# A change to a kernel

A Trainium2 kernel in raw Bass for eight cores. Each change is traced through the code before it is run; then its result is given, and at the end why.

## The inputs

From the reference program:

~~~python
kernel_name = 'mk_prb_d1_jaxref_1024_3732dc'
def setup_inputs(seed: int = 0):
    np.random.seed(seed)
    _w = jnp.asarray
    def _L0_attn_setup():
        import jax, jax.numpy as jnp
        import numpy as np
        B, T, D, H = (4, 2048, 1024, 16)
        HD = D // H
        def l2_norm(x, eps=1e-12):
            return x / jnp.maximum(jnp.linalg.norm(x, axis=-1, keepdims=True), eps)
        key = jax.random.key(seed)
        ks = jax.random.split(key, 11)
        std = 0.02
        w = lambda k, shape: jax.random.normal(k, shape, jnp.float32) * std
        return dict(x=jax.random.normal(ks[0], (B, T, D), jnp.float32), Wq=w(ks[1], (D, D)), Wk=w(ks[2], (D, D)), Wv=w(ks[3], (D, D)), Wgamma=w(ks[4], (D, H)), Wf1=w(ks[5], (D, HD)), Wf2=w(ks[6], (HD, D)), Wog1=w(ks[7], (D, HD)), Wog2=w(ks[8], (HD, D)), norm_w=jnp.ones((D,), jnp.float32), Wo=w(ks[9], (D, D)))
    _L0_attn_in = _L0_attn_setup()
    def _L0_ffn_setup():
        import jax, jax.numpy as jnp
        import numpy as np
        D_IN, D_HID = (1024, 4096)
        def _ternary(key, shape):
            return jax.random.randint(key, shape, -1, 2).astype(jnp.float32)
        def _tlin(x, w, s):
            return jnp.einsum('bsi,oi->bso', x, w) * s
        key = jax.random.key(seed)
        ks = jax.random.split(key, 12)
        inv = lambda fan: 1.0 / np.sqrt(fan).astype(np.float32)
        return {'x': jax.random.normal(ks[0], (4, 2048, D_IN), dtype=jnp.float32), 'w1_w': _ternary(ks[1], (D_HID, D_IN)), 'w1_s': jax.random.uniform(ks[2], (D_HID,), dtype=jnp.float32) * inv(D_IN), 'w2_w': _ternary(ks[3], (D_HID, D_IN)), 'w2_s': jax.random.uniform(ks[4], (D_HID,), dtype=jnp.float32) * inv(D_IN), 'h1_w': _ternary(ks[5], (D_HID, D_HID)), 'h1_s': jax.random.uniform(ks[6], (D_HID,), dtype=jnp.float32) * inv(D_HID), 'h2_w': _ternary(ks[7], (D_HID, D_HID)), 'h2_s': jax.random.uniform(ks[8], (D_HID,), dtype=jnp.float32) * inv(D_HID), 'w3_w': _ternary(ks[9], (D_IN, D_HID)), 'w3_s': jax.random.uniform(ks[10], (D_IN,), dtype=jnp.float32) * inv(D_HID)}
    _L0_ffn_in = _L0_ffn_setup()
    _d = {
        "L0_attn_x": _L0_attn_in["x"],
        "L0_attn_Wq": _L0_attn_in["Wq"],
        "L0_attn_Wk": _L0_attn_in["Wk"],
        "L0_attn_Wv": _L0_attn_in["Wv"],
        "L0_attn_Wgamma": _L0_attn_in["Wgamma"],
        "L0_attn_Wf1": _L0_attn_in["Wf1"],
        "L0_attn_Wf2": _L0_attn_in["Wf2"],
        "L0_attn_Wog1": _L0_attn_in["Wog1"],
        "L0_attn_Wog2": _L0_attn_in["Wog2"],
        "L0_attn_norm_w": _L0_attn_in["norm_w"],
        "L0_attn_Wo": _L0_attn_in["Wo"],
        "L0_ffn_w1_w": _L0_ffn_in["w1_w"],
        "L0_ffn_w1_s": _L0_ffn_in["w1_s"],
        "L0_ffn_w2_w": _L0_ffn_in["w2_w"],
        "L0_ffn_w2_s": _L0_ffn_in["w2_s"],
        "L0_ffn_h1_w": _L0_ffn_in["h1_w"],
        "L0_ffn_h1_s": _L0_ffn_in["h1_s"],
        "L0_ffn_h2_w": _L0_ffn_in["h2_w"],
        "L0_ffn_h2_s": _L0_ffn_in["h2_s"],
        "L0_ffn_w3_w": _L0_ffn_in["w3_w"],
        "L0_ffn_w3_s": _L0_ffn_in["w3_s"],
    }
    _x0 = _d["L0_attn_x"]
    _d["L0_attn_x"] = jax.random.normal(jax.random.fold_in(jax.random.key(seed), 1), (8, 4096, 1024), dtype=_x0.dtype)
    del _x0
    return _d
~~~

## The kernel

This version passes the check below. Parts that the changes do not touch are left out, as marked.

~~~python
import numpy as np
import ml_dtypes
import concourse.bass as bass
import concourse.mybir as mybir
from concourse.bass_utils import run_bass_kernel_spmd
from contextlib import ExitStack
BF16 = mybir.dt.bfloat16
F32 = mybir.dt.float32
AF = mybir.ActivationFunctionType
ALU = mybir.AluOpType
AX = mybir.AxisListType
BND = ml_dtypes.bfloat16
T, D, NH, HD, CH = 4096, 1024, 16, 64, 64
BT = 1024
NB = T // BT
NT = T // 128
SBK = 16
def _tile_ocp(w):
    din, dout = w.shape
    dc, oc = din // 128, dout // 128
    return np.ascontiguousarray(
        w.reshape(dc, 128, oc, 128).transpose(2, 1, 0, 3).reshape(oc, 128, dc * 128))
def host_prepare(inputs):
    g = lambda n: np.ascontiguousarray(np.asarray(inputs[n], dtype=np.float32))
    cm = {}
# ... lines 26 to 32 left out
    for nm, k in (("s1", "L0_ffn_w1_s"), ("s2", "L0_ffn_w2_s"),
                  ("sh1", "L0_ffn_h1_s"), ("sh2", "L0_ffn_h2_s"),
                  ("s3", "L0_ffn_w3_s")):
        cm[nm] = np.ascontiguousarray(g(k).reshape(-1, 128).T)
    by_half = np.arange(1024).reshape(8, 2, 64).transpose(1, 0, 2).reshape(-1)
    for nm, k in (("wq", "L0_attn_Wq"), ("wk", "L0_attn_Wk")):
        cm[nm] = np.ascontiguousarray(g(k).reshape(8, 128, 1024))
# ... lines 40 to 44 left out
    f1og1 = np.concatenate([g("L0_attn_Wf1"), g("L0_attn_Wog1")], axis=1)
    cm["f1og1"] = np.ascontiguousarray(f1og1.reshape(8, 128, 128).transpose(1, 0, 2).reshape(128, 1024))
    cm["f2og2"] = np.ascontiguousarray(np.concatenate([g("L0_attn_Wf2"), g("L0_attn_Wog2")[:, by_half]], axis=0))
    cm["actc"] = np.tile(np.array([[1e-5, 1.0, 4e-5, 0.0]], np.float32), (128, 1))
    su = np.triu(np.ones((CH, CH), np.float32), 1)
    iu = np.triu(np.ones((CH, CH), np.float32), 0)
    cm["mask"] = np.ascontiguousarray(
        np.concatenate([np.concatenate([su, iu], 1)] * 2, 0)).astype(BND)
    lc = np.zeros((128, 128), np.float32)
    lc[0:64, 0:64] = iu
# ... lines 55 to 63 stand in the diff
def declare_io(nc):
    d = {}
    def di(name, shape, dtype, kind="ExternalInput"):
        d[name] = nc.dram_tensor(name, list(shape), dtype, kind=kind).ap()
    di("x", (T, D), F32)
    di("xT", (D, T), F32)
    for nm in ("wq", "wk", "wv"):
# ... lines 71 to 76 left out
    di("h2t", (32, 128, 4096), F32)
    di("w3t", (8, 128, 4096), F32)
    di("wot", (8, 128, 1024), F32)
    for nm, n in (("s1", 32), ("s2", 32), ("sh1", 32), ("sh2", 32), ("s3", 8), ("nw", 8)):
        di(nm, (128, n), F32)
    di("actc", (128, 4), F32)
# ... lines 83 to 89 stand in the diff
        di(nm, (32, 128, T), BF16, kind="Internal")
    di("pd", (64, 2, 64, 8, 64), BF16, kind="Internal")
    for nm in ("nd", "ed"):
        di(nm, (64, 16, 64, 64), BF16, kind="Internal")
    di("fmd", (NT, 128, 2048), BF16, kind="Internal")
    di("vd", (64, 2, 64, 512), BF16, kind="Internal")
# ... lines 96 to 101 left out
    for tk in range(NT):
# ... lines 103 to 109 left out
def build_program():
    nc = bass.Bass("TRN2", target_bir_lowering=False)
    io = declare_io(nc)
    stack = ExitStack()
    PRE, PLACE, TAIL = unit_places()
# ... lines 115 to 117 left out
    def sem(name):
        return stack.enter_context(nc.semaphore("s_" + name))
    def sem2(name):
        return [sem(name + "0"), sem(name + "1")]
    def sem3(name):
        return [sem(name + "0"), sem(name + "1"), sem(name + "2")]
    def sem4(name):
        return [sem(name + "%d" % i) for i in range(4)]
    def sb(name, shape, dtype, st):
        return st.enter_context(nc.sbuf_tensor(name, shape, dtype))
    with stack:
        lcum = sb("c_lcum", [128, 128], BF16, stack)
# ... lines 130 to 136 stand in the diff
        sh1c = sb("c_sh1", [128, 32], F32, stack)
        sh2c = sb("c_sh2", [128, 32], F32, stack)
        s3c = sb("c_s3", [128, 8], F32, stack)
        nwc = sb("c_nw", [128, 8], F32, stack)
        f2og2 = sb("c_f2og2", [128, 1024], BF16, stack)
# ... lines 142 to 148 stand in the diff
        b45 = stack.enter_context(nc.psum_tensor("b45", [128, 1024], F32))
        b67 = stack.enter_context(nc.psum_tensor("b67", [128, 1024], F32))
        with ExitStack() as st:
# ... lines 152 to 154 left out
            pack = [sb("pack%d" % i, [128, 3072], BF16, st) for i in range(2)]
            gkb = sb("gkb", [128, 1024], BF16, st)
            em = sb("em", [128, 1024], BF16, st)
# ... lines 158 to 165 stand in the diff
            kt = [sb("kt%d" % i, [128, 1024], BF16, st) for i in range(2)]
            wqkv = sb("wqkv", [128, 3, 8, 1024], BF16, st)
            xn0 = sb("xn0", [128, 8, BT], BF16, st)
            xn = [xn0, sb("xn1", [128, 8, BT], BF16, st)]
            fm = [sb("fm%d" % i, [128, 24, 128], BF16, st) for i in range(2)]
# ... lines 171 to 176 stand in the diff
            tg = sb("tg", [128, 16], F32, st)
            gp = sb("gp", [128, 16], F32, st)
            ss = sb("ss", [128, 16], F32, st)
            rn = sb("rn", [128, 16], F32, st)
        HB = [sb("HB%d" % i, [128, 32 * BT], BF16, stack) for i in range(2)]
# ... lines 182 to 206 left out
        xy = [hst[0][:].bitcast(F32), hst[1][:].bitcast(F32), xy2[:], f2og2[:].bitcast(F32)]
        hds = (io["hd1"], io["hd2"], io["hd3"])
        E_STORES = 8 * SBK
        s_const, s_pw, s_wqkv = sem("const"), sem("pw"), sem3("wqkv")
# ... lines 211 to 217 stand in the diff
        s_gm, s_ga, s_gp, s_v, s_vc, s_vs = (
            sem("gm"), sem("ga"), sem("gp"), sem("v"), sem("vc"), sem2("vs"))
        s_gk, s_abs, s_ez, s_ln1, s_mn, s_gkb = (
            sem("gk"), sem("abs"), sem("ez"), sem("ln1"), sem("mn"), sem("gkb"))
# ... lines 222 to 232 stand in the diff
            sem("ma"), sem("m1"), sem("B"), sem("um"), sem("U"), sem("ku"), sem("pu"), sem("sa"), sem("S"),
            sem2("gmv"), sem("kt"))
        s_og, s_th, s_g, s_gb, s_gv, s_gl, s_gr, s_on, s_os = (
            sem("og"), sem("th"), sem("g"), sem("gb"), sem("gv"), sem("gl"), sem("gr"), sem("on"), sem("os"))
        s_wo, s_wn, s_ol = sem("wo"), sem("wn"), sem3("ol")
        s_fF, s_fW, s_fx, s_y1, s_y, s_ys = (
            sem("fF"), sem("fW"), sem4("fx"), sem("y1"), sem("y"), sem4("ys"))
# ... lines 240 to 242 left out
        def pe_unit(e, nu, both=True):
            b, u = nu // 64, nu % 64
            oc, ts = unit_ot(nu)
            slot, bk = nu // 4, nu % 2
# ... lines 247 to 256 left out
            for dc in range(8):
                mm = e.matmul(dn01[:, bk * 512:bk * 512 + 512], r[:, w + dc * 128:w + dc * 128 + 128],
# ... lines 259 to 263 left out
        def pe_unit_b(e, nu):
            b, u = nu // 64, nu % 64
            oc, ts = unit_ot(nu)
            bk = nu % 2
# ... lines 268 to 271 left out
            for dc in range(8):
                mm = e.matmul(b23[:, bk * 512:bk * 512 + 512], r[:, w + dc * 128:w + dc * 128 + 128],
                              xn[b % 2][:, dc, ts * 512:ts * 512 + 512], start=(dc == 0), stop=(dc == 7))
            mm.then_inc(s_l1b, 1)
        def pe_proj(e, tk, kind):
            b, c0 = tk // 8, (tk % 8) * 128
            for hf in range(2):
                for dc in range(8):
                    mm = e.matmul(b45[:, hf * 512:hf * 512 + 512], xn[b % 2][:, dc, c0:c0 + 128],
                                  wqkv[:, kind, dc, hf * 512:hf * 512 + 512], start=(dc == 0), stop=(dc == 7))
            return mm
        def pe_xnt(e, j):
            P = b45 if j >= 8 or j % 2 == 0 else b67
            e.wait_ge(s_xnm, j + 1)
            if 2 <= j < 8:
                e.wait_ge(s_xe, j - 1)
            for dc in range(8):
                mm = e.matmul(P[:, dc * 128:dc * 128 + 128], xnt_of(j)[:, dc * 128:dc * 128 + 128], ident[:],
                              start=True, stop=True)
            mm.then_inc(s_xT, 1)
        def pe_pack(e, tk, kind):
            if kind == 0:
                e.wait_ge(s_kb, tk + 1)
            if kind == 1:
                e.wait_ge(s_fk, tk + 1)
                e.wait_ge(s_ab, tk + 1)
            if kind == 2:
                e.wait_ge(s_fa, tk + 1)
                e.wait_ge(s_pk, tk + 1)
            for p in range(8):
                m = kind * 1024 + p * 128
# ... lines 303 to 312 stand in the diff
            F = fm[tk % 2]
            for pl in range(4):
                p = half * 4 + pl
                for hp in range(2):
                    r0 = hp * 64
                    o0 = hp * 512 + pl * 128
                    for c in range(2):
                        mm = e.matmul(b67[c * 64:c * 64 + 64, o0:o0 + 128], F[r0:r0 + 64, p, c * 64:c * 64 + 64],
                                      F[r0:r0 + 64, 8 + p:24:8, c * 64:c * 64 + 64],
                                      start=True, stop=True, tile_position=(r0, c * 64), skip_group_check=True)
            mm.then_inc(s_ap, 1)
        def tensor_p1(e):
            e.wait_ge(s_id, SBK)
            for j in range(4):
                pe_xnt(e, j)
            for nu in PRE[0:2]:
                pe_unit(e, nu)
            for j in range(4, 8):
# ... lines 331 to 337 stand in the diff
                    e.wait_ge(s_xe, 8 * (b + 1))
                if tk:
                    e.wait_ge(s_ep, tk)
# ... lines 341 to 346 left out
                if tk % 4 == 0:
                    if tk == 0:
                        e.wait_ge(s_pw, 3 * SBK)
                    for dc in range(8):
                        mm = e.matmul(b67[:, 0:512], f1og1[:, dc * 128:dc * 128 + 128],
                                      xn[b % 2][:, dc, c0:c0 + 512], start=(dc == 0), stop=(dc == 7))
                    mm.then_inc(s_z, 1)
                for dc in range(8):
# ... lines 355 to 368 stand in the diff
                    e.wait_ge(s_wqkv[1], 8 * SBK)
                pe_proj(e, tk, 1).then_inc(s_k, 1)
# ... lines 371 to 386 left out
                for hf in range(2):
                    mm = e.matmul(b45[:, hf * 512:hf * 512 + 512], zog[0:64, tk * 128:tk * 128 + 128],
# ... lines 389 to 406 left out
                e.wait_ge(s_gkb, tk + 1)
                if tk + 8 < NT:
                    e.wait_ge(s_xe, tk + 9)
                for hf in range(2):
                    mm = e.matmul(b45[:, hf * 512:hf * 512 + 512], lcum[:], gkb[:, hf * 512:hf * 512 + 512],
                                  start=True, stop=True)
                mm.then_inc(s_c1, 1)
                if tk:
                    e.wait_ge(s_ape, 2 * tk)
                else:
                    e.wait_ge(s_ga, 1)
                for hf in range(2):
                    mm = e.matmul(b67[:, hf * 512:hf * 512 + 512], lcum2[:], gkb[:, hf * 512:hf * 512 + 512],
                                  start=True, stop=True)
                mm.then_inc(s_c2, 1)
                for nu in PLACE[tk, 6]:
                    pe_unit(e, nu)
            for k, nu in enumerate(TAIL):
# ... lines 425 to 433 stand in the diff
                if k == 4:
                    pe_pack(e, NT - 1, 2)
                if k == 5:
                    e.wait_ge(s_fq, NT)
                    pe_ap(e, NT - 1, 0)
# ... lines 439 to 444 stand in the diff
            slot, n, bk = 64 + Gd // 2, k * 4 + blk, Gd % 2
            if half == 0:
                if ts == 0:
                    e.wait_ge(s_wl[slot % 3], SBK * (slot // 3 + 1))
                if G % 64 == 0:
                    e.wait_ge(s_hl[n % 2], 32 * SBK * (n // 2 + 1))
                if Gd < 2:
                    e.wait_ge(s_l1t, 256)
                else:
                    e.wait_ge(s_hg, Gd - 1)
            for dc in range(half * 16, half * 16 + 16):
                mm = e.matmul(dn01[:, bk * 512:bk * 512 + 512], ring[slot % 3][:, dc * 128:dc * 128 + 128],
                              HB[(n + 1) % 2][:, dc * BT + ts * 512:dc * BT + ts * 512 + 512],
                              start=(dc == 0), stop=(dc == 31))
            if half == 1:
                mm.then_inc(s_hm, 1)
# ... lines 461 to 464 left out
        def pe_chain(e, c, pos):
            tk, cp = c // 2, c % 2
            tb = tk % 2
            if pos == 0:
# ... lines 469 to 476 left out
                for p in range(8):
                    for hp in range(2):
# ... lines 479 to 483 left out
                        mm = e.matmul(b23[o0:o0 + 64, 512 + p * 64:512 + p * 64 + 64],
                                      fmr[tb][r0:r0 + 64, 8 + p, cp * 64:cp * 64 + 64], Sst[r0:r0 + 64, p * 64:p * 64 + 64],
                                      start=(p == 0), stop=False, tile_position=(r0, o0), skip_group_check=True)
                mm.then_inc(s_m1, 1)
            if pos == 2:
                e.wait_ge(s_B, c + 1)
                if c == 0:
                    e.wait_ge(s_em, NT)
                    e.wait_ge(s_ep, NT)
                else:
                    e.wait_ge(s_U, c)
                for p in range(8):
                    for hp in range(2):
                        r0 = hp * 64
                        mm = e.matmul(b45[r0:r0 + 64, p * 64:p * 64 + 64], er[tb][r0:r0 + 64, cp, p, :],
                                      Bsb[r0:r0 + 64, p * 64:p * 64 + 64],
                                      start=True, stop=True, tile_position=(r0, r0), skip_group_check=True)
                mm.then_inc(s_um, 1)
# ... lines 502 to 508 stand in the diff
                        o0 = 64 - r0
                        e.matmul(b67[r0:r0 + 64, p * 64:p * 64 + 64], kr[tb][r0:r0 + 64, cp, p * 64:p * 64 + 64],
                                 Usb[r0:r0 + 64, p * 64:p * 64 + 64],
                                 start=True, stop=True, tile_position=(r0, r0), skip_group_check=True)
                        mm = e.matmul(b23[o0:o0 + 64, 512 + p * 64:512 + p * 64 + 64], pr[tb][r0:r0 + 64, cp, p, :],
                                      Usb[r0:r0 + 64, p * 64:p * 64 + 64],
                                      start=False, stop=True, tile_position=(r0, o0), skip_group_check=True)
                mm.then_inc(s_pu, 1)
                if c:
                    e.wait_ge(s_th, c)
                for hp in range(2):
                    o0 = 64 - hp * 64
                    mm = e.matmul(b45[o0:o0 + 64, 512:1024], zog[64:128, c * 64:c * 64 + 64],
                                  f2og2[64:128, hp * 512:hp * 512 + 512],
                                  start=True, stop=True, tile_position=(64, o0), skip_group_check=True)
                mm.then_inc(s_og, 1)
        def pe_ot(e, tk, hf):
# ... lines 526 to 529 left out
            for i in range(4):
                m = hf * 512 + i * 128
                mm = e.matmul(b67[:, 512 + i * 128:640 + i * 128], gt[tk % 2][:, m:m + 128], ident[:],
# ... lines 533 to 546 left out
        def tensor_p4(e):
# ... lines 548 to 551 left out
            for m in range(32):
                blk, oc = m // 8, m % 8
# ... lines 554 to 556 left out
                if oc == 0:
                    e.wait_ge(s_hl[n % 2], 32 * SBK * (n // 2 + 1))
                for ts in range(2):
                    if m >= 2:
                        e.wait_ge(s_y, 2 * (m - 2) + ts + 1)
                    for dc in range(32):
                        mm = e.matmul(pf[:, ts * 512:ts * 512 + 512], ring[slot % 3][:, dc * 128:dc * 128 + 128],
                                      HB[(n + 1) % 2][:, dc * BT + ts * 512:dc * BT + ts * 512 + 512],
                                      start=(dc == 0), stop=(dc == 31))
                    mm.then_inc(s_fF, 1)
                if m == 0:
                    e.wait_ge(s_wn, 8)
                for ts in range(2):
# ... lines 570 to 572 left out
                    for dc in range(8):
                        mm = e.matmul(pw[:, ts * 512:ts * 512 + 512], wo[:, oc, dc * 128:dc * 128 + 128],
                                      oln[hh % 3][:, dc, :], start=(dc == 0), stop=(dc == 7))
                    mm.then_inc(s_fW, 1)
            for s in s_ys:
# ... lines 578 to 590 stand in the diff
                e.wait_ge(s_mv, j)
            e.bn_stats(st6[:, 0:6], x[:, 0:512]).then_inc(s_bn, 1)
            e.bn_stats(st6[:, 6:12], x[:, 512:1024]).then_inc(s_bn, 1)
            e.wait_ge(s_bn, 2 * (j + 1))
            if j >= 2:
                e.wait_ge(s_xnm, j - 1)
            e.bn_aggr(mv[:, (j % 2) * 2:(j % 2) * 2 + 2], st6[:]).then_inc(s_mv, 1)
        def dve_ln_norm(e, j):
# ... lines 599 to 602 left out
            e.tensor_scalar(xnt_of(j)[:], xb_of(j)[:], mv[:, (j % 2) * 2:(j % 2) * 2 + 1],
                            rst[:, j % 2:j % 2 + 1], op0=ALU.subtract, op1=ALU.mult).then_inc(s_xnm, 1)
        def dve_unit(e, nu):
            oc, ts = unit_ot(nu)
# ... lines 607 to 615 stand in the diff
            e.wait_ge(s_ap, n + 1)
            if half == 0 and tk:
                e.wait_ge(s_ns, 12 * SBK * tk)
            e.tensor_tensor(npt[:, half].rearrange("p a h t -> p h a t"),
                            b67[:].rearrange("p (h a t) -> p h a t", h=8, a=2),
                            mask[:].rearrange("p (a t) -> p a t", a=2).unsqueeze(1).broadcast_to((128, 8, 2, 64)),
                            op=ALU.mult).then_inc(s_ape, 1)
        def dve_fm(e, tk, kind):
            pb = tk % 2
            e.wait_ge(s_pT, 3 * tk + kind + 1)
            if kind == 2 and tk >= 2:
                e.wait_ge(s_fs[pb], SBK * (tk // 2))
            e.tensor_copy(fm[pb][:, kind * 8:kind * 8 + 8, :].rearrange("p a b -> p (a b)"),
                          b67[:]).then_inc(s_fk if kind == 0 else s_fq, 1)
        def vector_p1(e):
            for j in range(9):
                if j < 8:
# ... lines 633 to 644 stand in the diff
                if j < NT:
                    dve_ln_stats(e, j)
                for nu in PLACE[tk, 0]:
                    dve_unit(e, nu)
# ... lines 649 to 653 left out
                e.reduce_sum(ss[:], h16(ksq[:]), axis=AX.X).then_inc(s_ss, 1)
# ... lines 655 to 660 left out
                if tk:
                    e.wait_ge(s_eg, tk)
# ... lines 663 to 799 left out
        def vector_p4(e):
# ... lines 801 to 805 left out
            for n in range(64):
                m, ts = n // 2, n % 2
                oc = m % 8
# ... lines 809 to 816 left out
                e.tensor_tensor(b, b, pw[:, ts * 512:ts * 512 + 512], op=ALU.add).then_inc(s_y, 1)
        def act_rstd(e, j):
            r = rst[:, j % 2:j % 2 + 1]
            e.wait_ge(s_mv, j + 1)
            e.activation(r, mv[:, (j % 2) * 2 + 1:(j % 2) * 2 + 2], AF.Ln, bias=actc[:, 0:1]).then_inc(s_lnr, 1)
            e.wait_ge(s_lnr, j + 1)
            e.activation(r, r, AF.Exp, scale=-0.5).then_inc(s_rs, 1)
        def act_xe(e, j):
            P = b45 if j >= 8 or j % 2 == 0 else b67
# ... lines 826 to 835 stand in the diff
            if tk >= 2:
                e.wait_ge(s_fs[pb], SBK * (tk // 2))
            e.copy(fm[pb][:, 8:16, :].rearrange("p a b -> p (a b)"), b67[:]).then_inc(s_fa, 1)
        def act_unit(e, nu):
            oc, bk = unit_ot(nu)[0], nu % 2
            e.wait_ge(s_l1a, nu + 1)
            if nu >= 2:
                e.wait_ge(s_l1h, nu - 1)
# ... lines 844 to 870 stand in the diff
                e.wait_ge(s_q, tk + 1)
                if tk >= 2:
                    e.wait_ge(s_pk, tk - 1)
                e.activation(qb[pb][:], b45[:], AF.Silu).then_inc(s_qa, 1)
                if tk % 4 == 0:
                    e.wait_ge(s_z, tk // 4 + 1)
# ... lines 877 to 887 stand in the diff
                if tk >= 2:
                    e.wait_ge(s_kn, tk - 1)
                e.activation(kb[pb][:], b45[:], AF.Silu).then_inc(s_ka, 1)
# ... lines 891 to 896 stand in the diff
                if tk:
                    act_fa(e, tk - 1)
                for nu in PLACE[tk, 2]:
                    act_unit(e, nu)
                e.wait_ge(s_gk, tk + 1)
                if tk:
                    e.wait_ge(s_gkb, tk)
                e.activation(za[:], b45[:], AF.Abs).then_inc(s_abs, 1)
                e.wait_ge(s_abs, tk + 1)
                e.activation(za[:], za[:], AF.Exp, scale=-1.0).then_inc(s_ez, 1)
                e.wait_ge(s_ez, tk + 1)
                e.activation(za[:], za[:], AF.Ln, bias=actc[:, 1:2]).then_inc(s_ln1, 1)
# ... lines 909 to 911 left out
                if tk:
                    e.wait_ge(s_kn, tk)
# ... lines 914 to 920 left out
                for k in (4, 5):
                    for nu in PLACE[tk, k]:
                        act_unit(e, nu)
# ... lines 924 to 929 stand in the diff
                e.activation(em[:], b45[:], AF.Exp, scale=-1.0).then_inc(s_em, 1)
                e.wait_ge(s_c2, tk + 1)
                if tk:
                    e.wait_ge(s_ab, tk)
                e.activation(ea[:], b67[:], AF.Exp).then_inc(s_ea, 1)
                for nu in PLACE[tk, 6]:
                    act_unit(e, nu)
            for k, nu in enumerate(TAIL):
                if k == 0:
                    e.wait_ge(s_v, NT)
# ... lines 940 to 962 stand in the diff
                if Gd % 2:
                    act_hstore(e, Gd)
                J, ts = Gd // 2, Gd % 2
                g, q = J // 14, J % 14
                if g < 8 and q in (11, 12):
# ... lines 968 to 970 left out
                    e.copy(N[:, c:c + 1024], E[:, c:c + 1024]).then_inc(s_e16, 1)
        def act_chain(e, c, pos):
            tk, cp = c // 2, c % 2
            if pos == 2:
                e.wait_ge(s_um, c + 1)
                e.copy(Usb[:], b45[:, 0:512]).then_inc(s_U, 1)
# ... lines 977 to 1007 left out
        def slot_free(e, n):
# ... lines 1009 to 1013 left out
            elif m < 320:
                e.wait_ge(s_hm, 2 * (m - 63))
            else:
                e.wait_ge(s_fF, 2 * (m - 319))
        def slot_load(e, n):
# ... lines 1019 to 1025 left out
            else:
                src = io["w3t"][(n - 320) % 8]
            e.dma_start(out=ring[n % 3][:], in_=src).then_inc(s_wl[n % 3], SBK)
        def gpsimd_all(e):
            slot_load(e, 0)
# ... lines 1031 to 1038 stand in the diff
            e.dma_start(out=wgam[:], in_=io["wgam"][:]).then_inc(s_pw, SBK)
            e.wait_ge(s_xnm, 8)
            for kind, nm in enumerate(("wq", "wk", "wv")):
                for dc in range(8):
                    e.dma_start(out=wqkv[:, kind, dc, :], in_=io[nm][dc]).then_inc(s_wqkv[kind], SBK)
                for n in ((3,), (4,), (5,))[kind]:
                    slot_load(e, n)
            for n in range(6, 352):
# ... lines 1047 to 1049 left out
                if 311 <= n < 319:
                    e.dma_start(out=wo[:, n - 311, :], in_=io["wot"][n - 311]).then_inc(s_wo, SBK)
                slot_load(e, n)
# ... lines 1053 to 1065 stand in the diff
                    e.wait_ge(s_fF, 16 * (n - 9))
            for dc in range(d0, d1):
                e.dma_start(out=HB[(n + 1) % 2][:, dc * BT:dc * BT + BT],
                            in_=hds[k][dc, :, blk * BT:blk * BT + BT]).then_inc(s_hl[n % 2], SBK)
# ... lines 1070 to 1073 left out
        def sp_xload(e, j):
            e.wait_ge(s_xnm, j - 1)
            e.dma_start(out=xb[j % 2][:], in_=io["x"][j * 128:j * 128 + 128, :]).then_inc(s_xl[j % 2], SBK)
        def sp_kd(e, tk):
            pb = tk % 2
            e.wait_ge(s_kt, tk + 1)
# ... lines 1080 to 1085 stand in the diff
            e.wait_ge(s_fq, tk + 1)
            e.dma_start(out=io["fmd"][tk], in_=fm[pb][:, 8:24, :].rearrange("p a b -> p (a b)")).then_inc(s_fs[pb], SBK)
        def sp_npt(e, tk):
            e.wait_ge(s_ape, 2 * (tk + 1))
            for c in range(2):
                for hf in range(2):
                    e.dma_start(out=io["pd"][2 * tk + c, :, :, hf * 4:hf * 4 + 4, :].rearrange("h s p t -> s h (p t)"),
                                in_=npt[c * 64:c * 64 + 64, hf, 1].rearrange("s (h p) t -> s h (p t)", h=2)
                                ).then_inc(s_ns, SBK)
                    for hp in range(2):
                        u = hp * 8 + hf * 4
# ... lines 1097 to 1103 stand in the diff
            sp_xload(e, 9)
            sp_units(e, PRE)
            for tk in range(NT):
                pb, j = tk % 2, tk + 10
# ... lines 1108 to 1113 stand in the diff
                e.wait_ge(s_vc, tk + 1)
                for c in range(2):
                    e.dma_start(out=io["vd"][2 * tk + c].rearrange("h s w -> s h w"),
# ... lines 1117 to 1122 left out
                    sp_npt(e, tk - 1)
                for k in (5, 6):
# ... lines 1125 to 1137 stand in the diff
                        e.wait_ge(s, v)
        def sp_nload(e, g):
            if g:
                e.wait_ge(s_es, SBK * g)
            e.dma_start(out=N[:], in_=io["nd"][8 * g:8 * g + 8].rearrange("c u s t -> (c u) (s t)")).then_inc(s_nl, SBK)
        def sp_estore(e, g):
            e.wait_ge(s_e16, 4 * (g + 1))
            e.dma_start(out=io["ed"][8 * g:8 * g + 8].rearrange("c u s t -> (c u) (s t)"), in_=N[:]).then_inc(s_es, SBK)
        def sp_records(e, tk):
# ... lines 1147 to 1150 left out
            for dst, src in ((fmr[tb][:].rearrange("p a b -> p (a b)"), io["fmd"][tk]),
# ... lines 1152 to 1155 left out
                e.dma_start(out=dst, in_=src).then_inc(s_rr[tb], SBK)
            for c in range(2):
                for hp in range(2):
                    e.dma_start(out=er[tb][hp * 64:hp * 64 + 64, c],
                                in_=io["ed"][2 * tk + c, hp * 8:hp * 8 + 8].rearrange("p s t -> s p t")
                                ).then_inc(s_rr[tb], SBK)
        def sync_p2(e):
            e.wait_ge(s_l1b, 256)
# ... lines 1164 to 1170 stand in the diff
                    sp_nload(e, g)
                if oc < 16:
                    dma_hload(e, blk + 1, 2 * oc, 2 * oc + 2)
# ... lines 1174 to 1179 left out
        def sync_p3(e):
            for h in range(512):
# ... lines 1182 to 1187 left out
                J = h // 4
                blk, oc = J // 32, J % 32
# ... lines 1190 to 1216 left out
        def sp_fx(e, n):
            m, ts = n // 2, n % 2
            blk, oc = m // 8, m % 8
            if n >= 4:
                e.wait_ge(s_ys[n % 4], SBK * (n // 4))
# ... lines 1222 to 1229 stand in the diff
                m, ts = n // 2, n % 2
                blk, oc = m // 8, m % 8
                d = 4 * (n % 16)
                if blk < 3 and d < 32:
                    dma_hload(e, 9 + blk, d, d + 4)
# ... lines 1235 to 1241 left out
                e.dma_start(out=io["y"][oc, :, t0:t0 + 512], in_=xy[n % 4]).then_inc(s_ys[n % 4], SBK)
# ... lines 1243 to 1272 left out
def kernel(**inputs):
    cm, xs = host_prepare(inputs)
# ... lines 1275 to 1287 left out
~~~

## The check

Each version is built for the chip and then run in the instruction-level simulator with its race detector on. The run must end, and the outputs must be finite and agree with the reference within bounds. A version can fail by a data race, a semaphore race, a deadlock, NaN or inf, wrong values, a read of memory that it has not written, or a refusal by the build. The simulator fills memory that was never written with NaN and refuses most reads of bytes that still belong to an earlier tile.

## Change 1, to the kernel above

~~~diff
--- before.py
+++ after.py
@@ -55,9 +55,6 @@
     lc[64:128, 64:128] = iu
     cm["lcum"] = lc.astype(BND)
     cm["ident"] = np.eye(128).astype(BND)
-    sel = np.zeros((128, 2), np.float32)
-    sel[63, 0] = sel[127, 1] = 1.0
-    cm["sel"] = sel.astype(BND)
     cm["lcum2"] = (lc + np.eye(128, dtype=np.float32)).astype(BND)
     xs = [np.ascontiguousarray(np.asarray(inputs["L0_attn_x"][b], np.float32)) for b in range(8)]
     return cm, xs
@@ -83,7 +80,6 @@
     di("mask", (128, 128), BF16)
     di("lcum", (128, 128), BF16)
     di("ident", (128, 128), BF16)
-    di("sel", (128, 2), BF16)
     di("lcum2", (128, 128), BF16)
     di("y", (8, 128, T), F32, kind="ExternalOutput")
     for nm in ("hd1", "hd2", "hd3"):
@@ -130,7 +126,6 @@
         lcum2 = sb("c_lcum2", [128, 128], BF16, stack)
         mask = sb("c_mask", [128, 128], BF16, stack)
         ident = sb("c_ident", [128, 128], BF16, stack)
-        sel = sb("c_sel", [128, 2], BF16, stack)
         actc = sb("c_actc", [128, 4], F32, stack)
         s1c = sb("c_s1", [128, 32], F32, stack)
         s2c = sb("c_s2", [128, 32], F32, stack)
@@ -142,7 +137,7 @@
         zog = sb("zog", [128, T], BF16, stack)
         dec = sb("dec", [128, 64, 8], BF16, stack)
         tsl = [sb("tsl%d" % i, [128, 512], BF16, stack) for i in range(2)]
-        hst = [sb("hst%d" % i, [128, BT], BF16, stack) for i in range(2)]
+        hst = [sb("hst%d" % i, [128, BT], BF16, stack) for i in range(3)]
         ring = [sb("ring%d" % i, [128, 4096], BF16, stack) for i in range(3)]
         dn01 = stack.enter_context(nc.psum_tensor("dn01", [128, 1024], F32))
         b23 = stack.enter_context(nc.psum_tensor("b23", [128, 1024], F32))
@@ -158,8 +153,8 @@
             ep = sb("ep", [128, 1024], BF16, st)
             ea = sb("ea", [128, 1024], BF16, st)
             za = sb("za", [128, 1024], F32, st)
-            mn = sb("mn", [128, 1024], F32, st)
             ksq = sb("ksq", [128, 1024], F32, st)
+            mn = ksq
             kn = sb("kn", [128, 1024], F32, st)
             xb = [sb("xb%d" % i, [128, 1024], F32, st) for i in range(2)]
             xnt = [sb("xnt%d" % i, [128, 1024], BF16, st) for i in range(2)]
@@ -171,6 +166,7 @@
             npt = sb("npt", [128, 2, 2, 8, 64], BF16, st)
             f1og1 = sb("c_f1og1", [128, 1024], BF16, st)
             wgam = sb("c_wgam", [128, 128], BF16, st)
+            decr = sb("decr", [64, 1024], BF16, st)
             st6 = sb("st6", [128, 12], F32, st)
             mv = sb("mv", [128, 4], F32, st)
             rst = sb("rst", [128, 2], F32, st)
@@ -211,7 +207,7 @@
         s_wl = sem3("wl")
         s_xl, s_bn, s_mv, s_lnr, s_rs, s_xnm, s_xT = (
             sem2("xl"), sem("bn"), sem("mv"), sem("lnr"), sem("rs"), sem("xnm"), sem("xt"))
-        s_id, s_xp, s_actc = sem("id"), [sem("xp%d" % i) for i in range(6)], sem("actc")
+        s_id, s_xp, s_actc = sem("id"), [sem("xp%d" % i) for i in range(8)], sem("actc")
         s_z, s_zc, s_q, s_qa, s_k, s_ka, s_ksq = (
             sem("z"), sem("zc"), sem("q"), sem("qa"), sem("k"), sem("ka"), sem("ksq"))
         s_ss, s_ssm, s_rl, s_rn, s_kn = sem("ss"), sem("ssm"), sem("rl"), sem("rn"), sem("kn")
@@ -222,11 +218,11 @@
         s_c1, s_c2, s_ep, s_em, s_ea = sem("c1"), sem("c2"), sem("ep"), sem("em"), sem("ea")
         s_kb, s_eg, s_ab, s_pk = sem("kb"), sem("eg"), sem("ab"), sem("pk")
         s_xe, s_pT, s_fk, s_fa, s_fq = sem("xe"), sem("pT"), sem("fk"), sem("fa"), sem("fq")
-        s_dm, s_dc, s_ks, s_fs = sem("dm"), sem("dc"), sem2("ks"), sem2("fs")
+        s_dr, s_dm, s_dc, s_ks, s_fs = sem("dr"), sem("dm"), sem("dc"), sem2("ks"), sem2("fs")
         s_oT, s_oe = sem("oT"), sem("oe")
         s_ap, s_ape, s_ns = sem("ap"), sem("ape"), sem("ns")
         s_l1a, s_l1b, s_l1t, s_l1h = sem("l1a"), sem("l1b"), sem("l1t"), sem("l1h")
-        s_hs, s_hl, s_hm, s_hg = sem2("hs"), sem2("hl"), sem("hm"), sem("hg")
+        s_hs, s_hl, s_hm, s_hg = sem3("hs"), sem2("hl"), sem("hm"), sem("hg")
         s_nl, s_inv, s_e16, s_es = sem("nl"), sem("inv"), sem("e16"), sem("es")
         s_rr, s_bi = sem2("rr"), sem("bi")
         s_ma, s_m1, s_B, s_um, s_U, s_ku, s_pu, s_sa, s_S, s_gm2, s_kt = (
@@ -303,10 +299,11 @@
                 mm = e.matmul(b67[:, p * 128:p * 128 + 128], pack[tk % 2][:, m:m + 128], ident[:],
                               start=True, stop=True)
             mm.then_inc(s_pT, 1)
-        def pe_dec(e, tk):
-            e.wait_ge(s_ep, tk + 1)
+        def pe_dec(e):
+            e.wait_ge(s_dr, 2 * SBK * NT)
+            e.wait_ge(s_ape, 2 * NT)
             for p in range(8):
-                mm = e.matmul(b67[:, 528 + 2 * p:530 + 2 * p], ep[:, p * 128:p * 128 + 128], sel[:],
+                mm = e.matmul(b67[:, p * 64:p * 64 + 64], decr[:, p * 128:p * 128 + 128], ident[0:64, 0:64],
                               start=True, stop=True, skip_group_check=True)
             mm.then_inc(s_dm, 1)
         def pe_ap(e, tk, half):
@@ -331,7 +328,7 @@
                 pe_xnt(e, j)
             for nu in PRE[2:]:
                 pe_unit(e, nu)
-            e.wait_ge(s_const, 10 * SBK)
+            e.wait_ge(s_const, 9 * SBK)
             for tk in range(NT):
                 b, c0 = tk // 8, (tk % 8) * 128
                 if tk % 8 == 0:
@@ -355,14 +352,11 @@
                     mm = e.matmul(b67[:, 512:528], xn[b % 2][:, dc, c0:c0 + 128], wgam[:, dc * 16:dc * 16 + 16],
                                   start=(dc == 0), stop=(dc == 7))
                 mm.then_inc(s_gm, 1)
-                if tk:
-                    pe_dec(e, tk - 1)
                 for nu in PLACE[tk, 0]:
                     pe_unit(e, nu)
                 if tk:
                     e.wait_ge(s_zc, tk // 4 + 1)
                     e.wait_ge(s_ga, tk + 1)
-                    e.wait_ge(s_dc, tk)
                     pe_pack(e, tk - 1, 0)
                 e.wait_ge(s_qa, tk + 1)
                 if tk == 0:
@@ -425,9 +419,7 @@
                 pe_unit(e, nu)
                 if k == 1:
                     e.wait_ge(s_ea, NT)
-                    pe_dec(e, NT - 1)
                 if k == 2:
-                    e.wait_ge(s_dc, NT)
                     pe_pack(e, NT - 1, 0)
                 if k == 3:
                     pe_pack(e, NT - 1, 1)
@@ -439,6 +431,8 @@
                 if k == 6:
                     e.wait_ge(s_ape, 2 * NT - 1)
                     pe_ap(e, NT - 1, 1)
+                if k == 9:
+                    pe_dec(e)
         def pe_half_group(e, Gd, half):
             k, G = Gd // 256, Gd % 256
             blk, ts = G // 64, G % 2
@@ -502,7 +496,7 @@
             if pos == 4:
                 e.wait_ge(s_U, c + 1)
                 if c == 0:
-                    e.wait_ge(s_ape, 2 * NT)
+                    e.wait_ge(s_dc, 1)
                 for p in range(8):
                     for hp in range(2):
                         r0 = hp * 64
@@ -578,13 +572,15 @@
                 e.wait_ge(s, 16 * SBK)
         h16 = lambda ap: ap.rearrange("p (h j) -> p h j", h=16)
         def xb_of(j):
-            return xb[j % 2] if j >= 6 else (xb[0], xb[1], za, mn, ksq, kn)[j]
+            if j >= 8:
+                return xb[j % 2]
+            return (xb[0], xb[1], za, ksq, kn, npt[:].rearrange("p a b c d -> p (a b c d)").bitcast(F32), pack[0][:, 0:2048].bitcast(F32), pack[1][:, 0:2048].bitcast(F32))[j]
         def xnt_of(j):
             return xnt[j % 2] if j >= 6 else (xnt[0], xnt[1], em, ep, ea, gkb)[j]
         def dve_ln_stats(e, j):
             x = xb_of(j)
             if j < 8:
-                e.wait_ge(s_xp[j % 6], SBK * (j // 6 + 1))
+                e.wait_ge(s_xp[j], SBK)
             else:
                 e.wait_ge(s_xl[j % 2], SBK * (j // 2 - 3))
             if j:
@@ -607,9 +603,9 @@
             bk, O = nu % 2, (nu // 64) * 32 + oc
             e.wait_ge(s_l1b, nu + 1)
             e.wait_ge(s_l1t, nu + 1)
-            if ts == 0 and O >= 2:
-                e.wait_ge(s_hs[O % 2], SBK * (O // 2))
-            e.scalar_tensor_tensor(hst[O % 2][:, ts * 512:ts * 512 + 512], b23[:, bk * 512:bk * 512 + 512],
+            if ts == 0 and O >= 3:
+                e.wait_ge(s_hs[O % 3], SBK * (O // 3))
+            e.scalar_tensor_tensor(hst[O % 3][:, ts * 512:ts * 512 + 512], b23[:, bk * 512:bk * 512 + 512],
                                    s2c[:, oc:oc + 1], tsl[bk][:], op0=ALU.mult, op1=ALU.mult).then_inc(s_l1h, 1)
         def dve_ape(e, tk, half):
             n = 2 * tk + half
@@ -633,12 +629,16 @@
                     dve_ln_stats(e, j)
                 if j:
                     dve_ln_norm(e, j - 1)
-            e.wait_ge(s_const, 10 * SBK)
+            e.wait_ge(s_const, 9 * SBK)
             for nu in PRE[0:2]:
                 dve_unit(e, nu)
+            for nu in PRE[2:8]:
+                dve_unit(e, nu)
             dve_ln_stats(e, 8)
+            for nu in PRE[8:10]:
+                dve_unit(e, nu)
             dve_ln_norm(e, 8)
-            for nu in PRE[2:]:
+            for nu in PRE[10:]:
                 dve_unit(e, nu)
             for tk in range(NT):
                 pb, j = tk % 2, tk + 9
@@ -826,10 +826,10 @@
             b, c0 = j // 8, (j % 8) * 128
             e.wait_ge(s_xT, j + 1)
             e.copy(xn[b % 2][:, :, c0:c0 + 128], P[:].rearrange("p (a b) -> p a b", a=8)).then_inc(s_xe, 1)
-        def act_dec(e, tk):
-            e.wait_ge(s_dm, tk + 1)
-            e.copy(dec[:, 2 * tk:2 * tk + 2, :].rearrange("q c p -> q p c"),
-                   b67[:, 528:544].rearrange("q (p c) -> q p c", c=2)).then_inc(s_dc, 1)
+        def act_dec(e):
+            e.wait_ge(s_dm, 1)
+            e.copy(dec[:].rearrange("q c p -> q p c"),
+                   b67[:, 0:512].rearrange("q (p c) -> q p c", c=64)).then_inc(s_dc, 1)
         def act_fa(e, tk):
             pb = tk % 2
             e.wait_ge(s_pT, 3 * tk + 2)
@@ -844,27 +844,26 @@
             e.activation(tsl[bk][:], dn01[:, bk * 512:bk * 512 + 512], AF.Silu,
                          scale=s1c[:, oc:oc + 1]).then_inc(s_l1t, 1)
         def act_xload(e, j):
-            e.dma_start(out=xb_of(j)[:], in_=io["x"][j * 128:j * 128 + 128, :]).then_inc(s_xp[j % 6], SBK)
+            e.dma_start(out=xb_of(j)[:], in_=io["x"][j * 128:j * 128 + 128, :]).then_inc(s_xp[j], SBK)
         def scalar_p1(e):
             e.dma_start(out=actc[:], in_=io["actc"][:]).then_inc(s_actc, SBK)
             e.dma_start(out=ident[:], in_=io["ident"][:]).then_inc(s_id, SBK)
-            for j in range(6):
+            for j in range(8):
                 act_xload(e, j)
             e.wait_ge(s_actc, SBK)
             for j in range(8):
                 act_rstd(e, j)
-                if j in (2, 3):
-                    e.wait_ge(s_xnm, j - 1)
-                    act_xload(e, j + 4)
                 if 0 < j < 5:
                     act_xe(e, j - 1)
-            e.wait_ge(s_const, 10 * SBK)
+            e.wait_ge(s_const, 9 * SBK)
             for nu in PRE[0:2]:
                 act_unit(e, nu)
             for j in range(4, 8):
                 act_xe(e, j)
+            for nu in PRE[2:10]:
+                act_unit(e, nu)
             act_rstd(e, 8)
-            for nu in PRE[2:]:
+            for nu in PRE[10:]:
                 act_unit(e, nu)
             for tk in range(NT):
                 pb, j = tk % 2, tk + 9
@@ -877,11 +876,8 @@
                     e.copy(zog[:, tk * 128:tk * 128 + 512], b67[:, 0:512]).then_inc(s_zc, 1)
                 e.wait_ge(s_gm, tk + 1)
                 if tk:
-                    e.wait_ge(s_dm, tk)
                     e.wait_ge(s_gp, tk)
                 e.activation(tg[:], b67[:, 512:528], AF.Tanh, scale=0.5).then_inc(s_ga, 1)
-                if tk:
-                    act_dec(e, tk - 1)
                 for nu in PLACE[tk, 0]:
                     act_unit(e, nu)
                 e.wait_ge(s_k, tk + 1)
@@ -891,6 +887,7 @@
                 e.wait_ge(s_ka, tk + 1)
                 if tk:
                     e.wait_ge(s_ss, tk)
+                    e.wait_ge(s_gkb, tk)
                 e.square(ksq[:], kb[pb][:]).then_inc(s_ksq, 1)
                 for nu in PLACE[tk, 1]:
                     act_unit(e, nu)
@@ -924,6 +921,7 @@
                 e.wait_ge(s_c1, tk + 1)
                 if tk:
                     e.wait_ge(s_pk, tk)
+                    e.wait_ge(s_dr, 2 * SBK * tk)
                 e.activation(ep[:], b45[:], AF.Exp).then_inc(s_ep, 1)
                 if tk:
                     e.wait_ge(s_kb, tk)
@@ -940,23 +938,23 @@
                 if k < 8:
                     dma_hload(e, 0, 4 * k, 4 * k + 4)
                 act_unit(e, nu)
-                if k == 1:
-                    act_dec(e, NT - 1)
                 if k == 3:
                     act_fa(e, NT - 1)
+                if k == 10:
+                    act_dec(e)
         def act_gelu(e, Gd):
             k, G = Gd // 256, Gd % 256
             oc, ts, bk = (G % 64) // 2, G % 2, Gd % 2
             O = 128 + Gd // 2
             e.wait_ge(s_hm, Gd + 1)
             if ts == 0:
-                e.wait_ge(s_hs[O % 2], SBK * (O // 2))
-            e.activation(hst[O % 2][:, ts * 512:ts * 512 + 512], dn01[:, bk * 512:bk * 512 + 512], AF.Gelu,
+                e.wait_ge(s_hs[O % 3], SBK * (O // 3))
+            e.activation(hst[O % 3][:, ts * 512:ts * 512 + 512], dn01[:, bk * 512:bk * 512 + 512], AF.Gelu,
                          scale=(sh1c if k == 0 else sh2c)[:, oc:oc + 1]).then_inc(s_hg, 1)
         def act_hstore(e, Gd):
             k, blk, oc, O = 1 + Gd // 256, (Gd % 256) // 64, (Gd % 64) // 2, 128 + Gd // 2
             e.wait_ge(s_hg, Gd + 1)
-            e.dma_start(out=hds[k][oc, :, blk * BT:blk * BT + BT], in_=hst[O % 2][:]).then_inc(s_hs[O % 2], SBK)
+            e.dma_start(out=hds[k][oc, :, blk * BT:blk * BT + BT], in_=hst[O % 3][:]).then_inc(s_hs[O % 3], SBK)
         def scalar_p2(e):
             for Gd in range(256):
                 act_gelu(e, Gd)
@@ -1031,8 +1029,8 @@
             for i in range(4):
                 e.wait_ge(s_xp[i], SBK)
             slot_load(e, 1)
-            for i, v in ((4, 1), (5, 1), (0, 2), (1, 2)):
-                e.wait_ge(s_xp[i], v * SBK)
+            for i in range(4, 8):
+                e.wait_ge(s_xp[i], SBK)
             slot_load(e, 2)
             e.dma_start(out=f1og1[:], in_=io["f1og1"][:]).then_inc(s_pw, SBK)
             e.dma_start(out=f2og2[:], in_=io["f2og2"][:]).then_inc(s_pw, SBK)
@@ -1053,13 +1051,13 @@
         def sp_hstore(e, O):
             blk, oc = O // 32, O % 32
             e.wait_ge(s_l1h, 2 * (O + 1) if O else 3)
-            e.dma_start(out=hds[0][oc, :, blk * BT:blk * BT + BT], in_=hst[O % 2][:]).then_inc(s_hs[O % 2], SBK)
+            e.dma_start(out=hds[0][oc, :, blk * BT:blk * BT + BT], in_=hst[O % 3][:]).then_inc(s_hs[O % 3], SBK)
         def dma_hload(e, n, d0, d1):
             k, blk = n // 4, n % 4
             if d0 == 0:
                 Oe = k * 128 + blk * 32 + 32
-                e.wait_ge(s_hs[0], SBK * (Oe // 2))
-                e.wait_ge(s_hs[1], SBK * (Oe // 2))
+                for i in range(3):
+                    e.wait_ge(s_hs[i], SBK * ((Oe - i + 2) // 3))
                 if 2 <= n < 10:
                     e.wait_ge(s_hm, 64 * (n - 1))
                 if n >= 10:
@@ -1080,6 +1078,11 @@
             for c in range(2):
                 e.dma_start(out=io["kd"][2 * tk + c].rearrange("h s w -> s h w"),
                             in_=kt[pb][c * 64:c * 64 + 64, :].rearrange("p (h w) -> p h w", h=2)).then_inc(s_ks[pb], SBK)
+        def sp_decr(e, tk):
+            e.wait_ge(s_ep, tk + 1)
+            for c in range(2):
+                e.dma_start(out=decr[2 * tk + c:2 * tk + c + 1, :],
+                            in_=ep[c * 64 + 63:c * 64 + 64, :]).then_inc(s_dr, SBK)
         def sp_fmd(e, tk):
             pb = tk % 2
             e.wait_ge(s_fa, tk + 1)
@@ -1097,7 +1100,7 @@
                         e.dma_start(out=io["nd"][2 * tk + c, u:u + 4].rearrange("u s t -> s u t"),
                                     in_=npt[c * 64:c * 64 + 64, hf, 0, hp * 4:hp * 4 + 4, :]).then_inc(s_ns, SBK)
         def sync_p1(e):
-            for nm, dst in (("mask", mask), ("lcum", lcum), ("lcum2", lcum2), ("sel", sel), ("nw", nwc),
+            for nm, dst in (("mask", mask), ("lcum", lcum), ("lcum2", lcum2), ("nw", nwc),
                             ("s1", s1c), ("s2", s2c), ("sh1", sh1c), ("sh2", sh2c), ("s3", s3c)):
                 e.dma_start(out=dst[:], in_=io[nm][:]).then_inc(s_const, SBK)
             sp_xload(e, 8)
@@ -1108,6 +1111,7 @@
                 if j < NT:
                     sp_xload(e, j)
                 if tk:
+                    sp_decr(e, tk - 1)
                     sp_kd(e, tk - 1)
                 sp_units(e, PLACE[tk, 0])
                 sp_units(e, PLACE[tk, 1])
@@ -1125,13 +1129,14 @@
                     sp_units(e, PLACE[tk, k])
             for k, nu in enumerate(TAIL):
                 if k == 2:
+                    sp_decr(e, NT - 1)
                     sp_kd(e, NT - 1)
                 sp_units(e, (nu,))
                 if k == 7:
                     sp_fmd(e, NT - 1)
                     sp_npt(e, NT - 1)
                 if k == 15:
-                    for s, v in ((s_kn, NT), (s_ab, NT), (s_pk, NT), (s_kb, NT), (s_eg, NT), (s_dm, NT),
+                    for s, v in ((s_kn, NT), (s_ab, NT), (s_pk, NT), (s_kb, NT), (s_eg, NT), (s_dm, 1),
                                  (s_gkb, NT), (s_c2, NT), (s_ss, NT), (s_ksq, NT), (s_xT, NT), (s_pT, 3 * NT),
                                  (s_vs[0], 32 * SBK), (s_vs[1], 32 * SBK),
                                  (s_ks[0], 32 * SBK), (s_ks[1], 32 * SBK), (s_kt, NT)):
@@ -1164,7 +1169,7 @@
             e.wait_ge(s_fs[0], 16 * SBK)
             e.wait_ge(s_fs[1], 16 * SBK)
             e.wait_ge(s_ns, 12 * SBK * NT)
-            e.wait_ge(s_dc, NT)
+            e.wait_ge(s_dc, 1)
             for J in range(128):
                 blk, oc, g, q = J // 32, J % 32, J // 14, J % 14
                 if g < 8 and q == 0:
@@ -1222,8 +1227,8 @@
             t0 = blk * BT + ts * 512
             e.dma_start(out=xy[n % 4], in_=io["xT"][oc * 128:oc * 128 + 128, t0:t0 + 512]).then_inc(s_fx[n % 4], SBK)
         def sync_p4(e):
-            e.wait_ge(s_hs[0], SBK * 192)
-            e.wait_ge(s_hs[1], SBK * 192)
+            for s in s_hs:
+                e.wait_ge(s, SBK * 128)
             for n in range(3):
                 sp_fx(e, n)
             for n in range(64):
~~~

### Trace

1. The diff in order.
 - `sel` goes from the host constants, `declare_io`, SBUF and the const loads, and the const waits go from 10 to 9.
 - `hst` grows from 2 to 3 buffers, with `s_hs` as `sem3` and all `O % 2` indices becoming `O % 3`.
 - `mn` stops being its own 4096-byte tensor and becomes `ksq`, and ACT's square gains a wait on `s_gkb`.
 - `decr` [64,1024] bf16 is new in `st`, after `wgam`, with `s_dr` and `sp_decr`.
 - `s_xp` has 8 members, and `xb_of` places tiles 5, 6 and 7 in `npt`, `pack[0]` and `pack[1]`.
 - `pe_dec`/`act_dec` run once, in TAIL at k 9 and 10, on `b67[:, 0:512]`.
 - DVE and ACT order around PRE and tile 8 changes. `dma_hload` and `sync_p4` counts change.

2. Const count: mask, lcum, lcum2, nw, s1, s2, sh1, sh2, s3 are 9 loads, and 9*SBK is waited for on PE, DVE and ACT. This closes.

3. Does the third `hst` keep its counts? In phase 1, O=3 waits `s_hs[0]` for 16, which store 0 gives. In phase 2, O=128 has index 2 and waits 16*42; stores 2,5,...,125 are 42. O=129 waits 16*43 on index 0; stores 0..126 are 43. `dma_hload` with Oe=32 waits 11, 11 and 10 stores, 32 in all. `sync_p4` waits 128 each, 384 in all. Store O+3 cannot be issued before store O has fully counted, because its producer waits first, so one DMA at a time uses each semaphore. The counts hold.

4. Do the x loads race? `npt` holds 2*2*8*64 bf16 = 4096 bytes = 1024 fp32, and `pack[i][:, 0:2048]` holds the same. Each load has its own semaphore and the DVE waits for it. `sp_xload(8)` into `xb[0]` waits `s_xnm` 7, past the norm of tile 0, and tile 9 into `xb[1]` waits 8. Later writes of `npt` in `dve_ape` wait on `s_ap`, which lies downstream of the norms through PE. This holds.

5. Does the PRE reorder lock up? `act_rstd(8)` needs `s_mv` 9, which the DVE gives after PRE[2:8]; those units need ACT units that stand before `act_rstd(8)`. ACT unit 9 waits `s_l1h` 8, met by DVE units 0..7. DVE PRE[8:10] needs ACT units 8 and 9, also before. `sp_units(PRE)` follows xloads 8 and 9, whose waits of 7 and 8 norms precede all units. No cycle appears.

6. `decr`: each tk issues two row copies, ep partitions 63 and 127 into rows 2tk and 2tk+1. The next write of `ep` waits `s_dr` for 32*tk, the entire total issued up to then, so no partial count meets it. `pe_dec` waits 32*NT = 1024, all 64 rows, then contracts K=64 with `ident[0:64, 0:64]` into 64 columns per p, 512 in all, one bank. It also waits `s_ape` 64, so the last `b67` read is over. `act_dec` reads them as (p c) into `dec[q, c, p]`, which matches. Chain position 4 and `sync_p2` wait `s_dc` 1.

7. `mn = ksq`: ACT square for tk waits `s_ss` tk and `s_gkb` tk, so the earlier reduction and the last mn read are over. The write of mn within a trip stands in left-out DVE lines.

8. What does dropping `mn` do to addresses? `HB` is allocated after `st` closes, so `HB[0]` takes the bytes from the start of `st` and `HB[1]` the bytes 65536 to 131072 past that start. ACT fills `HB[1]` while phase 1 still runs: `if k < 8: dma_hload(e, 0, 4 * k, 4 * k + 4)` writes `HB[(0 + 1) % 2]` in TAIL. So which `st` tensors lie in that window is a correctness matter, and `hst` and `sel`, allocated before `st`, shift both alike.

9. Offsets, with A bytes for the three left-out lines 152 to 154. pack 12288, gkb/em/ep/ea 8192, za 4096, old mn 4096, ksq 4096, kn 4096, xb 8192, xnt 4096, kt 4096: before the change `wqkv` begins at A+53248, `xn0` at A+102400, `xn1` at A+118784. After it these are A+49152, A+98304 and A+114688. `decr` comes after `wgam`, too late to restore the offset.

10. What is A? TAIL units belong to block 3, so PE reads `xn[1]` then; the passing version needs xn1 at or past 131072, so A ≥ 12288. `kt[1]` is read by `sp_kd(e, NT - 1)` at TAIL k 2, while the load at k 0 already fills the first 8 KiB of the window; so kt should end by 65536, giving A ≤ 12288. Both bounds give 12288, which also is three pairs of [128,1024] bf16 tensors, such as `qb`, `kb` and a v pair. Then the old window was exactly `wqkv` plus `xn0`, 49152 + 16384 = 65536 bytes. That matches ACT's sole extra guard at k 0, `e.wait_ge(s_v, NT)`, the end of the last wqkv use.

11. With A = 12288 the changed layout has `wqkv` at 61440, `xn0` at 110592, `xn1` at 126976. The window 65536..131072 now includes the first 4096 bytes of `xn1`, that is dc 0 and dc 1 (2048 bytes each). In `HB[1]` those are bytes 61440 to 65536, dc 30 and 31, loaded by `dma_hload(e, 0, 28, 32)` at TAIL k=7.

12. Is that load ordered after PE's reads of xn1? Its waits are `s_hs` for Oe=32 at d0 == 0 only, satisfied by block 0 stores, and `s_v` NT. ACT issues it before `act_unit` of TAIL k=7, so it has waited at most for units up to k=6. PE's `pe_unit` and `pe_unit_b` for k=7 to 15 still read `xn[1][:, dc, ...]` for all dc, with dc 0 first. Nothing printed stands between them. The DMA write and the PE reads of the same bytes are unordered, and the later units would take hd1 data for xn, so values would suffer too.

13. Space: inside `st` the net is +2048 (`hst`) +2048 (`decr`) −4096 (`mn`), about zero. After `st` it grows by 2 KiB; the other tensors there are left out, so that total cannot be formed.

14. Weighing: the counts, reorder and decr path hold. The moved window of `HB[1]` over `xn1` follows on every schedule, resting on the inferred 12288 bytes and stack allocation. The detector would report the overlap before outputs are compared. The forecast is a data race in TAIL between the hd1 load and PE's reads of xn1.

Verdict before the run: it fails with a data race (chance of passing: 14 in 100).

### Result

The version failed with a data race.

~~~text
RaceCondition: Single-core race (core 0)
WRITE(HB1) without proper synchronization with prior op READ(xn1) which is PE instruction #8025, but this WRITE is only synchronized with PE instructions through #8024. The current op is SDMA packets on HWDGE queue of Activation (qActDynamicHW) engines 0,1,2,3,4,5,6,7,8,9,10,11,12,13,14,15 (#40 on engine 0).
Prior Instruction I-9334 :  PE Matmult out=[dt.float32@b23_set:[[1024, 128], [1, 512]]] in=[dt.bfloat16@xn1_set:[[8192, 128], [1, 512]], dt.bfloat16@ring1_set+3072:[[4096, 128], [1, 128]]] start_tensor_calc=True stop_tensor_calc=False tile_size=(128, 128) tile_position=(0, 0) 
Current Instruction I-43587 : ACT DMACopy out=[dt.bfloat16@HB1_set+30720:[[32768, 128], [1, 1024]]] in=[dt.bfloat16@hd1_set+15728640:[[4096, 128], [1, 1024]]] queue=qActDynamicHW mode=Copy oob_is_err=True cce_op=AluOpType.bypass single_packet=False ant_dge_precooked=True  update:S[s_hl0]+=16
~~~

## Trying a fix

Steps 11 and 12 found it: the WRITE at HB1 element 30720 is dc 30, sent by ACT's `dma_hload(e, 0, 28, 32)`, and READ(xn1) is PE's I-9334 with `start_tensor_calc=True`. A repair must supply 4096 bytes before `wqkv`. `decr` plus `f1og1`, placed between `ksq` and `kn`, give them without extra space.

~~~diff
--- before.py
+++ after.py
@@ -156,4 +156,6 @@
             ksq = sb("ksq", [128, 1024], F32, st)
             mn = ksq
+            decr = sb("decr", [64, 1024], BF16, st)
+            f1og1 = sb("c_f1og1", [128, 1024], BF16, st)
             kn = sb("kn", [128, 1024], F32, st)
             xb = [sb("xb%d" % i, [128, 1024], F32, st) for i in range(2)]
@@ -165,7 +167,5 @@
             fm = [sb("fm%d" % i, [128, 24, 128], BF16, st) for i in range(2)]
             npt = sb("npt", [128, 2, 2, 8, 64], BF16, st)
-            f1og1 = sb("c_f1og1", [128, 1024], BF16, st)
             wgam = sb("c_wgam", [128, 128], BF16, st)
-            decr = sb("decr", [64, 1024], BF16, st)
             st6 = sb("st6", [128, 12], F32, st)
             mv = sb("mv", [128, 4], F32, st)
~~~

Two 2048-byte tensors move every tensor from `kn` to `npt` back to its old distance from the start of `st`, so `xn1` clears `HB[1]`; the total is unchanged. Both moved tensors now lie under `HB[0]`, whose first load follows the waits on `s_l1b` 256 and `s_dc` 1. The remaining risk is a second fault that the first hid, in the shared `ksq`, in `decr`, or in the left-out tensors after `HB`. Chance of passing: 85 in 100.

The patched version passed the check.

The run confirms that the moved layout passes the whole check; the inferred byte offsets stay unprinted, and the patched version was not run on a chip. The patch cures the overlap, adds no wait and gives up no part of the change. "A repair must supply 4096 bytes before `wqkv`" is too strong: bytes between `xn0` and `xn1` also move `xn1`, and a wait that holds the load until PE's reads of `xn1` are over would order it without moving a tensor, if the load is also moved, for example behind ACT's last `act_unit` of TAIL: where it stands, PE's later units need the ACT units behind it. Moving `npt`, itself 4096 bytes, ahead of `wqkv` is another candidate, not run.

## Why change 1 failed

The deciding rule comes from the code's allocation order: `HB` is allocated after `st` closes and reuses its bytes, so an `st` tensor still being read has to lie outside whatever an early `HB` load writes, unless a wait orders the load after those reads. Before the change, `mn` kept `xn1` just past that window; no wait protected it.

A chip would be exposed to the same race: the Trainium skill's architecture page calls unsynchronised access to the same memory a real hazard, and PE could multiply hd1 data (not run).

The trace in hindsight. Steps 8 to 12 decided it.

Step 13 is loosely worded. "Inside `st` the net is +2048 (`hst`) +2048 (`decr`) −4096 (`mn`), about zero" holds for all the bytes in use while `st` is open; `hst` is allocated with `stack`, as step 8 itself says, so for the tensors of `st` alone the net is 2048 − 4096 = −2048 bytes. The verdict does not rest on it.

Step 12 is incomplete. Its reads "for k=7 to 15" omit the pair reported, which likely belongs to the second half of the k=6 unit: the `act_unit` before the load waits on `s_l1a`, the first half's count.

Step 10 rested on left-out lines: A = 12288 was inferred from two bounds. The reported write, at byte 61440 of `HB1`, agrees with it, and so does the pass once 4096 bytes stand ahead of `xn1` again; neither prints A. The write of `mn` in step 7 also stayed in left-out lines.

To carry over. When a tensor is removed, aliased or moved in a scope whose bytes a later scope reuses, recompute the offsets of the tensors after it. Check each early load into the reusing tensor against the reads and writes still pending on the bytes it now covers, and find the wait that orders it after them.
